# A change to a kernel

A Trainium2 kernel in Tile. Each change is traced through the code before it is run; then its result is given, and at the end why.

## The inputs

From the reference program:

~~~python
kernel_name = 'mk_gnn_preln_d1_gnn_r8_ca77dd'
_drawn_inputs = setup_inputs
def setup_inputs(seed: int=0):
    np.random.seed(seed)
    _w = jnp.asarray
    def _rec_inputs():
        import jax
        import jax.numpy as jnp
        _gk = jax.random.key(seed)
        x = -0.000202 + 1 * jax.random.normal(jax.random.fold_in(_gk, 1), (6250, 128), jnp.float32)
        src = jax.random.randint(jax.random.fold_in(_gk, 2), (200000,), 0, 6250, jnp.int32)
        dst = jnp.minimum((6250 * jax.random.uniform(jax.random.fold_in(_gk, 3), (200000,)) ** 2.0).astype(jnp.int32), 49999)
        _o = jnp.argsort(dst, stable=True)
        src = src[_o]
        dst = dst[_o]
        edge_attr_20 = jax.random.uniform(jax.random.fold_in(_gk, 11), (200000, 20), jnp.float32, 0.0, 1)
        edge_weight1 = jax.random.uniform(jax.random.fold_in(_gk, 13), (200000, 1), jnp.float32, 0.0, 1)
        return (x, src, dst, edge_attr_20, edge_weight1)
    x, src, dst, edge_attr_20, edge_weight1 = _rec_inputs()
    def _L0_gnn_setup():
        import jax, jax.numpy as jnp
        import numpy as np
        N_ATOMS = 6250
        N_PAIRS = 200000
        F = 128
        NF = 128
        RBF = 20
        LOG2 = float(np.log(2.0))
        def shifted_softplus(x):
            return jax.nn.softplus(x) - LOG2
        key = jax.random.key(seed)
        ks = jax.random.split(key, 12)
        inv = lambda n: 1.0 / np.sqrt(n)
        return {'atomic_embedding': jax.random.normal(ks[0], (N_ATOMS, F), jnp.float32), 'pair_indices': jax.random.randint(ks[1], (2, N_PAIRS), 0, N_ATOMS, jnp.int32), 'f_ij': jax.random.uniform(ks[2], (N_PAIRS, RBF), jnp.float32), 'f_ij_cutoff': jax.random.uniform(ks[3], (N_PAIRS, 1), jnp.float32), 'W_in': jax.random.normal(ks[4], (F, NF), jnp.float32) * inv(F), 'W_f1': jax.random.normal(ks[5], (RBF, NF), jnp.float32) * inv(RBF), 'b_f1': jnp.zeros((NF,), jnp.float32), 'W_f2': jax.random.normal(ks[6], (NF, NF), jnp.float32) * inv(NF), 'b_f2': jnp.zeros((NF,), jnp.float32), 'W_o1': jax.random.normal(ks[7], (NF, F), jnp.float32) * inv(NF), 'b_o1': jnp.zeros((F,), jnp.float32), 'W_o2': jax.random.normal(ks[8], (F, F), jnp.float32) * inv(F), 'b_o2': jnp.zeros((F,), jnp.float32)}
    _L0_gnn_all = _L0_gnn_setup()
    _L0_gnn_in = {k: v for k, v in _L0_gnn_all.items() if k in ('W_in', 'W_f1', 'b_f1', 'W_f2', 'b_f2', 'W_o1', 'b_o1', 'W_o2', 'b_o2')}
    del _L0_gnn_all
    return {'x': x, 'src': src, 'dst': dst, 'edge_attr_20': edge_attr_20, 'edge_weight1': edge_weight1, 'L0_gnn_W_in': _L0_gnn_in['W_in'], 'L0_gnn_W_f1': _L0_gnn_in['W_f1'], 'L0_gnn_b_f1': _L0_gnn_in['b_f1'], 'L0_gnn_W_f2': _L0_gnn_in['W_f2'], 'L0_gnn_b_f2': _L0_gnn_in['b_f2'], 'L0_gnn_W_o1': _L0_gnn_in['W_o1'], 'L0_gnn_b_o1': _L0_gnn_in['b_o1'], 'L0_gnn_W_o2': _L0_gnn_in['W_o2'], 'L0_gnn_b_o2': _L0_gnn_in['b_o2']}
def setup_inputs(seed=0):
    import zlib
    import numpy as np
    out = dict(_drawn_inputs(seed))
    spreads = {'L0_gnn_b_f1': (0.0, 0.1),
     'L0_gnn_b_f2': (0.0, 0.1),
     'L0_gnn_b_o1': (0.0, 0.1),
     'L0_gnn_b_o2': (0.0, 0.1)}
    factors = {}
    for name, (base, spread) in spreads.items():
        noise = np.random.default_rng([zlib.crc32(name.encode()), seed]).standard_normal(out[name].shape)
        drawn = base * np.exp(spread * noise) if base else spread * noise
        out[name] = jnp.asarray(drawn.astype(out[name].dtype))
    for name, factor in factors.items():
        out[name] = (out[name] * factor).astype(out[name].dtype)
    return out
~~~

## The kernel

This version passes the check below. Parts that the changes do not touch are left out, as marked.

~~~python
from contextlib import ExitStack
import concourse.bass as bass
import concourse.tile as tile
from concourse import mybir
from concourse._compat import with_exitstack
F32 = mybir.dt.float32
BF16 = mybir.dt.bfloat16
I32 = mybir.dt.int32
I16 = mybir.dt.int16
F16 = mybir.dt.float16
AF = mybir.ActivationFunctionType
ALU = mybir.AluOpType
AX = mybir.AxisListType
PSUM = bass.MemoryType.PSUM
DRAM = bass.MemoryType.DRAM
SP = mybir.EngineType.SP
EPS = 1e-5
P = 128
SC = 1024
SEG = 512
GRP = 16
CAP = 32
OVC = 64
SLOTS = GRP * CAP + OVC
MP0 = 5
MPGAPS = (3, 2, 3)
MPEND = 4
RND = 6
RKQ = 8
# ... lines 30 to 36 stand in the diff
@with_exitstack
def tile_gnn(ctx: ExitStack, tc: tile.TileContext, x, fB, cT, srcT, srcr, dstr, win_, wf1, wf2, bias, bo1c, wo1,
             wo2, consts, ident, out, n_edges):
    nc = tc.nc
    N = out.shape[0]
    NP = x.shape[0]
    NB, RB, BE = fB.shape
    EP = NB * BE
    KF = 6 * RB
    K1 = KF + 3
    FE = RB * BE // P
    NSC = EP // SC
    HALF = NSC // 2
    spread = big(NSC)
    NCH = -(-n_edges // P)
    NQ = -(-NCH // 4)
    NPT = NP // P
    groups = node_groups(NP)
    tgroups = [(g * 512, min(4, (NP - g * 512) // P)) for g in range(-(-NP // 512))]
    NG = len(groups)
    caps = base_caps(NP, NSC)
    ACC_R = NP + P
    ZR = 10 if ACC_R % 10 == 0 else 1
    K1_END, K2_END, K3_END = 2, 8, 140
    Z2, Z3 = [0,0,1,1,2,2,3,3,4,4], [5+2*j for j in range(10)]
    CE = min(128, EP // P)
    GN = NP // GRP
    mpq = sorted_quads(NQ)
    mpi = {q: n for n, q in enumerate(mpq)}
    units = unit_its(mpq)
    plain = {q: n for n, q in enumerate(q for q in range(NQ) if q not in mpi)}
    scat = [0] * (NQ + 12)
    for q in range(NQ):
        if q not in mpi:
            scat[q + 3] += min(4, NCH - 4 * q)
    for q in mpq[1::2]:
        scat[q + 10] += 1
    RET = max(120, sum(scat) - 64)
    ret_at = min(i for i in range(len(scat)) if sum(scat[:i + 1]) >= RET)
    cp = ctx.enter_context(tc.tile_pool(name="cp", bufs=1))
    dp = ctx.enter_context(tc.tile_pool(name="dp", bufs=1, space=DRAM))
    edge = ctx.enter_context(ExitStack())
    ld = edge.enter_context(tc.tile_pool(name="ld", bufs=3))
    wk = edge.enter_context(tc.tile_pool(name="wk", bufs=2))
    sp_ = edge.enter_context(tc.tile_pool(name="sp", bufs=5))
    ps = edge.enter_context(tc.tile_pool(name="ps", bufs=2, space=PSUM))
    accs = []
    for k in range(NACC):
        a_ = dp.tile([ACC_R, P], F32, name=f"acc{k}")
        accs.append(a_)
    tab = dp.tile([NP * 3, P], BF16, name="tab")
    reld = dp.tile([NSC, SC], BF16, name="reld")
    src16 = dp.tile([NSC, SC], I16, name="src16")
    fsd = dp.tile([NB, 6, RB * BE], BF16, name="fsd")
    dropd = dp.tile([P, EP // P], BF16, name="dropd")
    con = cp.tile([P, 16], F32, name="con")
    loads = {}
    st = {}
    fst = {}
    idt = cp.tile([P, P], F32, name="idt")
    x_sb = cp.tile([P, NPT, P], F32, name="x_sb")
# ... lines 98 to 104 stand in the diff
    srcT_sb = cp.tile([P, EP // P], I16, name="srcT_sb")
    cT_sb = cp.tile([P, EP // P], F32, name="cT_sb")
    wo1_sb = cp.tile([P, P], F32, name="wo1_sb")
    wo2_sb = cp.tile([P, P], F32, name="wo2_sb")
    accT = cp.tile([P, NP], F32, name="accT")
    zero = accT[:, :ACC_R // ZR]
    iot = cp.tile([P, SLOTS], F16, name="iot")
    tri = cp.tile([P, P], BF16, name="tri")
    onesb = cp.tile([P, P], BF16, name="onesb")
    onesf = cp.tile([P, P], F32, name="onesf")
    thr = cp.tile([P, GRP - 1], F32, name="thr")
    ge = cp.tile([P, 4 * RKQ, GRP + 1], BF16, name="ge")
    dropT = cp.tile([P, EP // P], BF16, name="dropT")
    mos = []
    for i in range(2):
        mo_ = cp.tile([P, 132], F32, name=f"mo{i}")
        mos.append(mo_)
    rowid = con[:, 0:1]
    wgt = con[:, 1:2]
    wgt2 = con[:, 2:3]
    trash = con[:, 3:4]
    half = con[:, 4:5]
    lane = con[:, 13:14]
    def zero_piece(eng, k, j, parts=1):
        v = accs[k].rearrange("(p t) f -> p (t f)", p=P).rearrange("p (r e) -> r p e", r=ZR)
        w = ACC_R // ZR // parts
        for h in range(parts):
            eng.dma_start(v[j][:, h * w:(h + 1) * w], zero[:, :w])
    def xt_load(g):
        o, T = groups[g]
        nc.sync.dma_start(x_sb[:, o // P:o // P + T], x[o:o + T * P, :].rearrange("(t p) f -> p t f", p=P))
    pst = {}
    def prep_stat(g):
        o, T = groups[g]
        bn = wk.tile([P, 4, 6], F32, tag="bn", name="bn", bufs=1)
        mv = wk.tile([P, 4, 2], F32, tag="mv", name="mv", bufs=1)
        for t in range(T):
            nc.vector.bn_stats(bn[:, t], x_sb[:, o // P + t])
        for t in range(T):
            nc.vector.bn_aggr(mv[:, t], bn[:, t])
        var = wk.tile([P, 4], F32, tag="var", name="var", bufs=1)
        nc.vector.tensor_scalar(var[:, :T], mv[:, :T, 1], EPS, None, op0=ALU.add)
        pst[g] = {"mv": mv, "var": var}
    def prep_rs0(g):
        T = groups[g][1]
        r0 = wk.tile([P, 4], F32, tag="r0", name="r0", bufs=1)
        nc.scalar.activation(r0[:, :T], pst[g]["var"][:, :T], AF.Ln)
        nc.scalar.activation(r0[:, :T], r0[:, :T], AF.Exp, scale=-0.5)
        pst[g]["r0"] = r0
    def prep_norm(g):
# ... lines 155 to 162 left out
        for t in range(T):
            nc.vector.tensor_scalar(xn[:, t], x_sb[:, o // P + t], pst[g]["mv"][:, t, 0:1], rs[:, t:t + 1],
                                    op0=ALU.subtract, op1=ALU.mult)
        pst[g]["xn"] = xn
    def prep_tp(g):
        T = groups[g][1]
        hps = ps.tile([P, 4, P], F32, tag="B", name="hps", bufs=4)
# ... lines 170 to 177 left out
    def prep_mm(g):
        T = groups[g][1]
        xps = ps.tile([P, 4, P], F32, tag="B", name="xps", bufs=4)
# ... lines 181 to 186 left out
        nc.scalar.copy(x3[:, :T, 0], pst[g]["xs"][:, :T])
        pst[g]["x3"] = x3
    def prep_rm(g):
        T = groups[g][1]
        rm = wk.tile([P, 4, P], F32, tag="rm", name="rm", bufs=1)
        nc.vector.tensor_tensor(rm[:, :T], pst[g]["xs"][:, :T], pst[g]["x3"][:, :T, 0], op=ALU.subtract)
        pst[g]["rm"] = rm
    def prep_x2(g):
        T = groups[g][1]
        nc.scalar.copy(pst[g]["x3"][:, :T, 1], pst[g]["rm"][:, :T])
    def prep_x3(g):
        o, T = groups[g]
        w = T * P
        x3 = pst[g]["x3"]
        nc.vector.tensor_tensor(x3[:, :T, 2], pst[g]["rm"][:, :T], x3[:, :T, 1], op=ALU.subtract)
        tab_write(g)
    def tab_write(g):
        o, T = groups[g]
        nc.sync.dma_start(tab[o * 3:(o + T * P) * 3, :].rearrange("(t p k) f -> p t k f", t=T, k=3),
                          pst[g]["x3"][:, :T])
        del pst[g]
    def fb_load(b):
        t_ = ld.tile([P, FE], F32, tag="fb", name="fb", bufs=2)
        nc.sync.dma_start(t_, fB[b].rearrange("r e -> (r e)").rearrange("(p e) -> p e", p=P))
        fst[b] = {"f": t_}
    def fb_1(b):
        f3 = wk.tile([P, 3, FE], BF16, tag="f3", name="f3", bufs=2)
        nc.scalar.copy(f3[:, 0], fst[b]["f"])
        fst[b]["f3"] = f3
    def fb_2(b):
        fr = wk.tile([P, FE], F32, tag="fr", name="fr", bufs=1)
        nc.vector.tensor_tensor(fr, fst[b]["f"], fst[b]["f3"][:, 0], op=ALU.subtract)
        fst[b]["fr"] = fr
    def fb_3(b):
        nc.scalar.copy(fst[b]["f3"][:, 1], fst[b]["fr"])
    def fb_4(b):
        f3 = fst[b]["f3"]
        nc.vector.tensor_tensor(f3[:, 2], fst[b]["fr"], f3[:, 1], op=ALU.subtract)
        v = fsd[b].rearrange("g (p e) -> p g e", p=P)
        nc.sync.dma_start(v[:, 0:3], f3[:, 0:1].to_broadcast([P, 3, FE]))
        nc.sync.dma_start(v[:, 3:5], f3[:, 1:2].to_broadcast([P, 2, FE]))
        nc.sync.dma_start(v[:, 5:6], f3[:, 2:3])
        del fst[b]
    def load_sc(s):
        n = min(SC, NQ * SEG - s * SC)
        pp, hh, nh = s % HALF, s // HALF, n // SEG
        top = caps[s]
        ft = fts[s % len(fts)]
        b, o = s * SC // BE, s * SC % BE
# ... lines 236 to 249 stand in the diff
        j = q % 2
        z = ps.tile([P, 512], F32, tag="A", name="z", bufs=4)
        nc.tensor.matmul(z, ws, ft[:K1, j * SEG:(j + 1) * SEG], start=True, stop=True)
        st.setdefault(q, {})["z"] = z
    def s1_exp(q):
        e = wk.tile([P, 512], F32, tag="e", name="e")
        nc.scalar.activation(e, st[q]["z"], AF.Abs)
        nc.scalar.activation(e, e, AF.Exp, scale=-1.0)
        st[q]["e"] = e
    def s1_ln(q):
        e = st[q]["e"]
        nc.scalar.activation(e, e, AF.Ln, bias=half, scale=0.5)
        st[q]["l"] = e
# ... lines 263 to 270 stand in the diff
            return
        sb = loads[q // 2][1]
        j = q % 2
        eq = wk.tile([P, 4, P], F32, tag="eq", name="eq")
        nc.vector.tensor_tensor(eq, sb[:, j * SEG:(j + 1) * SEG].rearrange("p (c i) -> p c i", c=4),
                                srcT_sb[:, q * 4:q * 4 + 4].unsqueeze(2).to_broadcast([P, 4, P]), op=ALU.is_equal)
        st[q]["eq"] = eq
    def s1_guard(q):
        a = wk.tile([P, 512], F32, tag="a", name="a")
        nc.vector.scalar_tensor_tensor(a, st[q]["z"], 0.0, st[q]["l"], op0=ALU.max, op1=ALU.add)
        st[q]["a"] = a
    def nchunks(q):
        return min(4, NCH - 4 * q)
    def s2_pe_x(q):
# ... lines 285 to 300 stand in the diff
            nc.scalar.mul(xc[:, c, :], st[q]["xg"][:, c, :], cT_sb[:, 4 * q + c:4 * q + c + 1])
        st[q]["xc"] = xc
    def s2_m(q):
        m = part_new(q) if q in mpi else ms[plain[q] % 2]
        nc.vector.tensor_tensor(m[:, :, :P], st[q]["W"], st[q]["xc"], op=ALU.mult)
        st[q]["m"] = m
    def s3_pe(q):
        if q in mpi:
            return
        m = st[q]["m"]
        st[q]["p"] = []
        for h in range(2):
            pp = ps.tile([P, 2, 256], F32, tag="B", name="pp", bufs=4)
            for c in range(2):
                k = 2 * h + c
                nc.tensor.matmul(pp[:, c, :129], st[q]["eq"][:, k, :], m[:, k, :129], start=True, stop=True)
            st[q]["p"].append(pp)
    def s3_copy(q, h):
        if q in mpi:
            return
        if h == 0:
            st[q]["s"] = sp_.tile([P, 4, 132], F32, tag="s", name="s")
        nc.scalar.copy(st[q]["s"][:, 2 * h:2 * h + 2, :129], st[q]["p"][h][:, :, :129])
    def s3_idx(q):
        if q in mpi:
            return
        s = st[q]["s"]
        jf = sp_.tile([P, 4], F32, tag="jf", name="jf")
        if late.get("jg") != q // 8:
            late["jg"] = q // 8
            late["jd"] = sp_.tile([P, 32], F32, tag="jd", name="jd", bufs=2)
            q8 = q // 8 * 32
            n8 = min(32, EP // P - q8)
            nc.vector.tensor_scalar(late["jd"][:, :n8], srcT_sb[:, q8:q8 + n8], trash, None, op0=ALU.subtract)
        jd = late["jd"][:, 4 * (q % 8):4 * (q % 8) + 4]
        ji = sp_.tile([P, 4], I32, tag="ji", name="ji")
        nc.vector.scalar_tensor_tensor(jf, s[:, :, 128], wgt2, jd, op0=ALU.is_lt, op1=ALU.mult)
        nc.vector.tensor_scalar(ji, jf, trash, None, op0=ALU.add)
        st[q]["ji"] = ji
    def acc_of(k):
        if k < K1_END:
            return 0
        if k < K2_END:
            return k % 2
        if k < K3_END:
            return k % 3
        if k < RET:
            return k % 4
        return 1 + k % 3
    sc_n = [0]
    def scatter(s, ji):
        k = acc_of(sc_n[0])
        sc_n[0] += 1
        nc.gpsimd.indirect_dma_start(out=accs[k][:, :], out_offset=bass.IndirectOffsetOnAxis(ap=ji, axis=0), in_=s,
# ... lines 355 to 357 left out
    def quad_cols(t, q, d, n):
        v = t[:, 4 * q:4 * (q + d * (n - 1)) + 4]
        return v if n == 1 else bass.AP(v.tensor, v.offset, [v.ap[0], [4 * d, n], [1, 4]])
    def rank_group(r):
# ... lines 362 to 369 left out
        nc.vector.tensor_tensor(ge[:, :nc4, 1:GRP], srcf.unsqueeze(2).to_broadcast(n),
                                thr.unsqueeze(1).to_broadcast(n), op=ALU.is_ge)
        G = wk.tile([P, 4 * RKQ, GRP], BF16, tag="G", name="G", bufs=1)
        nc.vector.tensor_tensor(G[:, :nc4], ge[:, :nc4, :GRP], ge[:, :nc4, 1:], op=ALU.subtract)
# ... lines 374 to 381 left out
    def before_me(ps_t, src, w):
# ... lines 383 to 386 left out
        for k in range(1, 4):
            nc.tensor.matmul(o[:, :, k * w:], onesb, v[:, :, :(4 - k) * w], start=False, stop=(k == 3))
    def rank_count(r):
        n = rk[r]["n"]
        t = ps.tile([P, 512], F32, tag="B", name="rkp", bufs=4)
        before_me(t[:, :n * GRP], rk[r]["G"].rearrange("p x g -> p (x g)"), GRP)
        rk[r]["ps"] = t
    def rank_own(r):
        n = rk[r]["n"]
        pr = wk.tile([P, 4 * RKQ, GRP], F32, tag="pr", name="pr", bufs=1)[:, :n]
        nc.vector.tensor_tensor(pr, rk[r]["ps"][:, :n * GRP].rearrange("p (x g) -> p x g", g=GRP), rk[r]["G"],
# ... lines 398 to 403 left out
    def rank_over(r):
        t = ps.tile([P, 512], F32, tag="B", name="rko", bufs=4)
        before_me(t[:, :rk[r]["n"]], rk[r]["ov"], 1)
        rk[r]["po"] = t
    def rank_slot(r):
# ... lines 409 to 415 left out
        nc.vector.scalar_tensor_tensor(tn, po, float(GRP * CAP), a, op0=ALU.add, op1=ALU.subtract)
# ... lines 417 to 425 left out
    def perm_oh(q):
        r, j = divmod(mpi[q], RKQ)
        pm = wk.tile([P, 4, SLOTS], BF16, tag="pm", name="pm")
        for c in range(4):
            nc.vector.tensor_scalar(pm[:, c], iot[:, :SLOTS], rk[r]["pos"][:, 4 * j + c:4 * j + c + 1], None,
                                    op0=ALU.is_equal)
# ... lines 432 to 437 left out
    def part_rem(q, k):
        pt = mp[q]["pt"]
        a = pt[:, :, (k - 1) * P:k * P]
        nc.vector.tensor_tensor(pt[:, :, k * P:(k + 1) * P], a, high(a), op=ALU.subtract)
        if k == 1:
            r, j = divmod(mpi[q], RKQ)
            nc.vector.tensor_copy(pt[:, :, 3 * P:PW], rk[r]["ext"][:, 4 * j:4 * j + 4])
        else:
            del st[q]
    def permute(q, s):
        t = ps.tile([P, 512], F32, tag="B", name="pq", bufs=4)
# ... lines 449 to 452 left out
    def perm_out(q, s):
        a, b = divmod(s, 2)
# ... lines 455 to 457 left out
    def perm_loc(q, a):
        lo = wk.tile([P, 2], F32, tag=f"lo{a}", name="lo", bufs=RND + 2 + 2 * a)
        nc.vector.tensor_scalar(lo, mp[q]["ms", a][:, :, 3 * P], float(GN // 2), None, op0=ALU.add)
        mp[q]["lo", a] = lo
    def over_pe(q):
        h = mpi[q] % 2 * OVC
        t = ps.tile([P, 512], F32, tag="B", name="po", bufs=4)
# ... lines 465 to 483 left out
    def over_row(q):
        t = ps.tile([P, 512], F32, tag="B", name="orow", bufs=4)
        nc.tensor.matmul(t[:, :P], onesf, mp[q]["dg"], start=True, stop=True)
        mp[q]["row"] = t
    def over_eq(q):
        eq = wk.tile([P, P], F32, tag="oeq", name="oeq", bufs=1)
        nc.vector.tensor_scalar(eq, mp[q].pop("row")[:, :P], mp[q]["so"], None, op0=ALU.is_equal)
        mp[q]["eq"] = eq
    def over_sum(q):
        t = ps.tile([P, 512], F32, tag="B", name="osum", bufs=4)
# ... lines 494 to 499 left out
    def over_ji(q):
        s, so = mp[q]["os"], mp[q]["so"]
        jd = sp_.tile([P, 2], F32, tag="ojd", name="ojd", bufs=2)
        nc.vector.tensor_scalar(jd[:, 0:1], so, float(GN // 2), trash, op0=ALU.add, op1=ALU.subtract)
        nc.vector.scalar_tensor_tensor(jd[:, 1:2], s[:, P + 2:P + 3], wgt2, jd[:, 0:1], op0=ALU.is_lt, op1=ALU.mult)
        ji = sp_.tile([P, 1], I32, tag="oji", name="oji", bufs=2)
# ... lines 506 to 509 left out
    def unit_oh(r, s):
        for q in mpq[r * RND:(r + 1) * RND]:
            so = wk.tile([P, GN], BF16, tag="so", name="so", bufs=RND)
            nc.vector.tensor_scalar(so, iot[:, :GN], mp[q]["lo", s // 2][:, s % 2:s % 2 + 1], None, op0=ALU.is_equal)
            mp[q]["oh"] = so
    un = {}
    def unit_pe(r, s):
        ts = []
        for g in range(4):
            t = ps.tile([P, 512], F32, tag="B", name="un", bufs=4)
            ts.append(t)
        qs = mpq[r * RND:(r + 1) * RND]
        for q in qs:
            for k in range(3):
                for g in range(4):
                    v = slice(g * CAP, (g + 1) * CAP)
                    nc.tensor.matmul(ts[g][:, :GN], mp[q]["ms", s // 2][v, s % 2, k * P:(k + 1) * P], mp[q]["oh"][v],
                                     start=(q == qs[0] and k == 0), stop=(q == qs[-1] and k == 2))
        un[r, s] = ts
    def unit_evac(r, s):
        for g, t in enumerate(un.pop((r, s))):
            o = (4 * s + g) * GN
            v = accT[:, o:o + GN]
            if r == 0:
                nc.vector.tensor_copy(v, t[:, :GN])
            else:
                nc.vector.tensor_tensor(v, t[:, :GN], v, op=ALU.add)
    def s3_scatter(q):
        if q in mpi:
            return
        for c in range(nchunks(q)):
            scatter(st[q]["s"][:, c, :P], st[q]["ji"][:, c:c + 1])
        del st[q]
    idx = {}
    late = {}
    def load_idx(s, lo, hi, tag, **kw):
        dst_sb = wk.tile([HALF, hi - lo], I32, tag=tag, name="dst_sb", **kw)
        nc.sync.dma_start(dst_sb, dstr[s * HALF:(s + 1) * HALF, lo:hi])
        src_i = wk.tile([HALF, hi - lo], I32, tag=tag, name="src_i", **kw)
        nc.sync.dma_start(src_i, srcr[s * HALF:(s + 1) * HALF, lo:hi])
        idx[s, lo] = (dst_sb, src_i)
    def src_cols(a, b):
        t_ = wk.tile([P, b - a], I32, tag="f3", name="srci", bufs=2)
        nc.sync.dma_start(t_, srcT[:, a:b])
        late["srci"] = t_
    def src_narrow(a, b, eng):
        eng.tensor_copy(srcT_sb[:, a:b], late["srci"])
    def src_cast(s, lo, hi, eng, tag, **kw):
        s16 = wk.tile([HALF, hi - lo], I16, tag=tag, name="s16", **kw)
        eng.tensor_copy(s16, idx[s, lo][1])
        nc.sync.dma_start(src16[s * HALF:(s + 1) * HALF, lo:hi], s16)
    with tc.manual_schedule():
        nc.scalar.preload_act_table_set("natural_log_exp_and_others")
        nc.gpsimd.memset(zero, 0.0)
        for j in range(ZR * 4 // 10):
            zero_piece(nc.gpsimd, 0, j)
        fts = []
        for i in range(3):
            ft_ = cp.tile([P, SC], BF16, name=f"ft{i}")
            fts.append(ft_)
            nc.gpsimd.memset(ft_[96:P, :], 1.0)
        nc.gpsimd.iota(iot, pattern=[[1, SLOTS]], base=0, channel_multiplier=0, allow_small_or_imprecise_dtypes=True)
        xt_load(0)
        nc.scalar.dma_start(con, consts)
        fb_load(0)
        nc.scalar.dma_start(idt, ident)
        load_idx(0, 0, SC, "pm")
        nc.sync.dma_start(win_sb, win_)
        nc.sync.dma_start(w1f, wf1)
# ... lines 579 to 590 stand in the diff
        nc.vector.memset(dropT, 0.0)
        nc.vector.memset(ge[:, :, 0:1], 1.0)
        nc.vector.memset(ge[:, :, GRP:], 0.0)
        nc.vector.tensor_scalar(tri, iot[:, :P], lane, None, op0=ALU.is_gt)
        nc.vector.tensor_scalar(thr, iot[:, 1:GRP], float(GN), None, op0=ALU.mult)
        def split3(dst, src, rows, c0, tag):
            p = wk.tile([rows, 3, P], BF16, tag="e", name=f"{tag}_parts")
            r = wk.tile([rows, P], F32, tag="xc", name=f"{tag}_rem")
            nc.vector.tensor_copy(p[:, 0], src)
            nc.vector.tensor_tensor(r, src, p[:, 0], op=ALU.subtract)
            nc.vector.tensor_copy(p[:, 1], r)
            nc.vector.tensor_tensor(p[:, 2], r, p[:, 1], op=ALU.subtract)
            nc.vector.tensor_scalar(dst, p[:, 0], con[:rows, c0:c0 + 1], None, op0=ALU.mult)
            for k in range(1, 3):
                nc.vector.scalar_tensor_tensor(dst, p[:, k], con[:rows, c0 + k:c0 + k + 1], dst, op0=ALU.mult,
# ... lines 606 to 618 stand in the diff
            return rel_f
        def rel_ext(k, rel_f):
            nc.vector.tensor_reduce(ext[:, k:k + 1], rel_f, axis=AX.X, op=ALU.max)
            nc.vector.tensor_reduce(ext[:, 3 + k:4 + k], rel_f, axis=AX.X, op=ALU.min)
        prep_stat(0)
        prep_rs0(0)
        fb_1(0)
        prep_norm(0)
        prep_tp(0)
        fb_2(0)
        prep_relu(0)
        prep_mm(0)
        fb_3(0)
        fb_4(0)
        rel0 = rel(0, 0, SC, "pt")
        prep_x1(0)
        prep_rm(0)
        prep_x2(0)
        prep_x3(0)
        src_cast(0, 0, SC, nc.gpsimd, "pt")
# ... lines 639 to 649 stand in the diff
        for i in range(2):
            m_ = cp.tile([P, 4, 132], F32, name=f"m{i}")
            nc.vector.tensor_copy(m_[:, :, 128:129], wgt.unsqueeze(1).to_broadcast([P, 4, 1]))
            ms.append(m_)
        for mo_ in mos:
            nc.vector.tensor_copy(mo_[:, P + 2:P + 3], wgt)
        if NQ > 2:
            load_sc(1)
        if NB > 1:
            fb_load(1)
        for j in range(ZR):
            zero_piece(nc.sync, 1, j)
        hooks = {}
        def at(i, point, fn, *a):
            hooks.setdefault((i, point), []).append((fn, a))
        def run(i, point):
            for fn, a in hooks.pop((i, point), []):
                fn(*a)
        def late_cols():
            nc.sync.dma_start(cT_sb[:, CE:], cT[:, CE:])
        at(1 if spread else 0, "D2", rel_ext, 0, rel0)
        if CE < EP // P:
            at(7, "L", late_cols)
            w = -(-(EP // P - CE) // 2)
            for i, a, b in ((11, CE, CE + w), (13, CE + w, EP // P)):
                at(i, "L", src_cols, a, b)
                at(i + 1, "D2", src_narrow, a, b, nc.vector)
        def half_load(k):
            t_ = wk.tile([HALF, 2, SEG], I32, tag="pm", name="half")
            v = slice(k * SEG, (k + 1) * SEG)
            nc.sync.dma_start(t_[:, 0], dstr[HALF:2 * HALF, v])
            nc.sync.dma_start(t_[:, 1], srcr[HALF:2 * HALF, v])
            idx[1, k * SEG] = (t_[:, 0], t_[:, 1])
        def half_piece(k):
            lo, hi = k * SEG, (k + 1) * SEG
            r = rel(1, lo, hi, "x3", bufs=1)
            src_cast(1, lo, hi, nc.vector, "h", bufs=1)
            rel_ext(1 + k, r)
        for k in range(2):
            at(k + 1 if spread else 0, "L", half_load, k)
            at(2 * k + 3 if spread else 0, "D2", half_piece, k)
        for j in range(ZR):
            at(Z2[j] if spread else 0, "L", zero_piece, nc.sync, 2, j)
        for j in range(ZR):
            at(Z3[j] if spread else 0, "L", zero_piece, nc.sync, 3, j)
        for g in range(1, NG):
            if not spread:
                xt_load(g)
                for fn in (prep_stat, prep_rs0, prep_norm, prep_tp, prep_relu, prep_mm, prep_x1, prep_rm, prep_x2,
                           prep_x3):
# ... lines 700 to 723 left out
        def late_loads():
            nc.sync.dma_start(bo2b, bias[1:2, :].to_broadcast([P, P]))
# ... lines 726 to 728 left out
        def late_bias():
            nc.vector.tensor_scalar(nbo1, bo1_sb, -1.0, None, op0=ALU.mult)
            bb = wk.tile([P, 4, P], F32, tag="rm", name="bb", bufs=1)
            nc.vector.tensor_copy(bb[:, 0], bo1_sb.to_broadcast([P, P]))
            bps = ps.tile([P, 4, P], F32, tag="B", name="bps", bufs=4)
# ... lines 734 to 742 left out
        def r0_tp(g):
            T = tgroups[g][1]
            tp = ps.tile([P, 4, P], F32, tag="B", name="rtp", bufs=4)
# ... lines 746 to 753 left out
        def x_bias(t):
            n = min(4, NPT - t)
            v = x_sb[:, t:t + n]
            nc.vector.tensor_tensor(v, v, bo2b.unsqueeze(1).to_broadcast([P, n, P]),
# ... lines 758 to 849 left out
    dmax = cp.tile([P, 1], F32, name="dmax")
    nc.vector.tensor_reduce(dmax, dropT, axis=AX.X, op=ALU.max)
    flagf = cp.tile([HALF, 6], F32, name="flagf")
    nc.vector.tensor_scalar(flagf[:, 0:3], ext[:, 0:3], float(WIN), None, op0=ALU.is_ge)
    nc.vector.tensor_scalar(flagf[:, 3:6], ext[:, 3:6], 0.0, None, op0=ALU.is_lt)
    fps = ps.tile([1, 8], F32, tag="A", name="fps", bufs=4)
    nc.tensor.matmul(fps[:, 0:6], onesc[:HALF], flagf, start=True, stop=True)
    nc.tensor.matmul(fps[:, 6:7], onesc, dmax, start=True, stop=True)
    flag1 = cp.tile([1, 1], F32, name="flag1")
    nc.vector.tensor_reduce(flag1, fps[:, 0:7], axis=AX.X, op=ALU.max)
    flagi = cp.tile([1, 1], I32, name="flagi")
    nc.vector.tensor_scalar(flagi, flag1, 0.0, float(NCH), op0=ALU.is_gt, op1=ALU.mult)
    trips = nc.values_load(flagi, min_val=0, max_val=NCH, skip_runtime_bounds_check_because="0 or the number of chunks")
    with tc.For_i(0, trips, 1) as ci:
        dcol = wk.tile([P, 1], I32, bufs=1, tag="dcol", name="dcol")
        nc.sync.dma_start(dcol, dstr.rearrange("s (e o) -> (s e) o", o=1)[bass.ds(ci * P, P), :])
        rcol = wk.tile([P, 1], BF16, bufs=1, tag="rcol", name="rcol")
        nc.sync.dma_start(rcol, reld.rearrange("s (e o) -> (s e) o", o=1)[bass.ds(ci * P, P), :])
        scol = wk.tile([P, 1], I32, bufs=1, tag="scol", name="scol")
        nc.sync.dma_start(scol, srcr.rearrange("s (e o) -> (s e) o", o=1)[bass.ds(ci * P, P), :])
        ccol = wk.tile([P, 1], F32, bufs=1, tag="ccol", name="ccol")
        nc.sync.dma_start(ccol, cT[:, bass.ds(ci, 1)])
        xcol = wk.tile([P, 1], BF16, bufs=1, tag="xcol", name="xcol")
        nc.sync.dma_start(xcol, dropd[:, bass.ds(ci, 1)])
        sb = wk.tile([P, P], I32, bufs=1, tag="oeq", name="fsb")
        nc.sync.dma_start(sb, srcr.rearrange("s e -> (s e)")[bass.ds(ci * P, P)].unsqueeze(0).to_broadcast([P, P]))
        ft = wk.tile([P, P], BF16, tag="oh", name="fft")
        nc.vector.memset(ft[96:P, :], 1.0)
        fsel = fsd.rearrange("b g (r e) -> b (g r) e", r=RB)
        nc.sync.dma_start(ft[:KF, :], fsel[bass.ds(ci // (BE // P), 1), :, bass.ds((ci % (BE // P)) * P, P)]
                          .rearrange("o m e -> (o m) e"))
        x3 = wk.tile([P, 3, P], BF16, tag="pt", name="fx3")
        nc.gpsimd.indirect_dma_start(out=x3.rearrange("p k f -> p (k f)"), out_offset=None,
                                     in_=tab.rearrange("(n k) f -> n (k f)", k=3),
                                     in_offset=bass.IndirectOffsetOnAxis(ap=dcol[:, 0:1], axis=0))
        ok = wk.tile([P, 4], F32, bufs=1, tag="ok", name="ok")
        nc.vector.tensor_scalar(ok[:, 0:1], rcol, float(WIN), None, op0=ALU.is_ge)
        nc.vector.tensor_scalar(ok[:, 1:2], rcol, 0.0, None, op0=ALU.is_lt)
        nc.vector.tensor_tensor(ok[:, 2:3], ok[:, 0:1], ok[:, 1:2], op=ALU.add)
        nc.vector.scalar_tensor_tensor(ok[:, 3:4], ok[:, 2:3], xcol, ccol, op0=ALU.max, op1=ALU.mult)
        xw = wk.tile([P, P], F32, bufs=1, tag="rm", name="fxw")
        nc.vector.tensor_tensor(xw, x3[:, 0], x3[:, 1], op=ALU.add)
        nc.vector.tensor_tensor(xw, xw, x3[:, 2], op=ALU.add)
        z = ps.tile([P, P], F32, tag="A", name="fz", bufs=4)
        nc.tensor.matmul(z, ws, ft[:K1, :], start=True, stop=True)
        e = wk.tile([P, P], F32, tag="e", name="fe")
        nc.scalar.activation(e, z, AF.Abs)
        nc.scalar.activation(e, e, AF.Exp, scale=-1.0)
        nc.scalar.activation(e, e, AF.Ln, bias=half, scale=0.5)
# ... lines 899 to 905 stand in the diff
        nc.vector.scalar_tensor_tensor(m[:, :P], W, ok[:, 3:4], xw, op0=ALU.mult, op1=ALU.mult)
        eq = wk.tile([P, P], F32, tag="eq", name="feq")
        nc.vector.tensor_tensor(eq, sb, scol.to_broadcast([P, P]), op=ALU.is_equal)
        pp = ps.tile([P, 132], F32, tag="B", name="fpp", bufs=4)
        nc.tensor.matmul(pp[:, :129], eq, m[:, :129], start=True, stop=True)
        s = wk.tile([P, P], F32, bufs=1, tag="dg", name="fs")
        nc.scalar.copy(s, pp[:, :P])
        dlt = wk.tile([P, 2], F32, bufs=1, tag="dlt", name="dlt")
        nc.vector.tensor_scalar(dlt[:, 0:1], scol, trash, None, op0=ALU.subtract)
        nc.vector.scalar_tensor_tensor(dlt[:, 1:2], pp[:, 128:129], wgt2, dlt[:, 0:1], op0=ALU.is_lt, op1=ALU.mult)
        ji = wk.tile([P, 1], I32, bufs=1, tag="fji", name="fji")
        nc.vector.tensor_scalar(ji, dlt[:, 1:2], trash, None, op0=ALU.add)
        nc.gpsimd.indirect_dma_start(out=accs[1][:, :], out_offset=bass.IndirectOffsetOnAxis(ap=ji[:, 0:1], axis=0),
                                     in_=s, in_offset=None, compute_op=ALU.add)
    edge.close()
    la = ctx.enter_context(tc.tile_pool(name="la", bufs=TAIL_AHEAD + 2))
    tk = ctx.enter_context(tc.tile_pool(name="tk", bufs=3))
    pt = ctx.enter_context(tc.tile_pool(name="pt", bufs=2, space=PSUM))
    with tc.manual_schedule():
        tl = {}
        TG = len(tgroups)
        def t_load(g, k):
            o, T = tgroups[g]
            t_ = la.tile([P, 4, P], F32, tag=f"a{k}", name="ta_in")
            nc.sync.dma_start(t_[:, :T], accs[k][o:o + T * P, :].rearrange("(t p) f -> p t f", p=P))
            tl.setdefault(g, {})[k] = t_
        def t_sum1(g):
            T = tgroups[g][1]
            a2 = tl[g][2]
            nc.gpsimd.tensor_tensor(a2[:, :T], a2[:, :T], tl[g][3][:, :T], op=ALU.add)
        def t_sum2(g):
            T = tgroups[g][1]
            a1 = tl[g][1]
            eng = nc.vector if g % 2 else nc.gpsimd
            eng.tensor_tensor(a1[:, :T], a1[:, :T], tl[g][2][:, :T], op=ALU.add)
        def t_tp(g):
            tp = pt.tile([P, 4, P], F32, tag="tp", name="tp")
            for t in range(tgroups[g][1]):
                nc.tensor.transpose(tp[:, t, :], tl[g][1][:, t, :], idt)
            tl[g]["tp"] = tp
        def t_cp(g):
            o, w = tgroups[g][0], tgroups[g][1] * P
            oT = tk.tile([P, 512], F32, tag="oT", name="oT")
            nc.vector.tensor_tensor(oT[:, :w], tl[g]["tp"].rearrange("p t f -> p (t f)")[:, :w], accT[:, o:o + w],
                                    op=ALU.add)
            tl[g]["oT"] = oT
        def t_z(g):
            w = tgroups[g][1] * P
            z = pt.tile([P, 512], F32, tag="z", name="tz", bufs=4)
            nc.tensor.matmul(z[:, :w], wo1_sb, tl[g]["oT"][:, :w], start=True, stop=True)
            tl[g]["z"] = z
        def t_ln(g):
# ... lines 958 to 960 left out
            nc.scalar.activation(e[:, :w], z[:, :w], AF.Abs, bias=bo1_sb)
            nc.scalar.activation(e[:, :w], e[:, :w], AF.Exp, scale=-1.0)
            l = tk.tile([P, 512], F32, tag="l", name="tl")
            nc.scalar.activation(l[:, :w], e[:, :w], AF.Ln, bias=half, scale=0.5)
# ... lines 965 to 1021 left out
def clear(i, busy, n=1):
    while any(i + k in busy for k in range(n)):
        i += 1
    return i
def runs(qs):
    out, k = [], 0
    while k < len(qs):
        n, d = 1, qs[k + 1] - qs[k] if k + 1 < len(qs) else 1
        while k + n < len(qs) and qs[k + n] == qs[k] + n * d:
            n += 1
        out.append((k, qs[k], d, n))
        k += n
    return out
def node_groups(n):
    first = min(EARLY_N, n)
    return [(0, first // P)] + [(o, min(2, (n - o) // P)) for o in range(first, n, 256)]
def big(n_sc):
    return n_sc >= 64
def prep_start(g):
    busy = unit_its(sorted_quads(4 * PREP_GAP * (g + 8)))
    return clear(7 + PREP_GAP * (g - 1), busy, 2) - 1
def base_caps(n, n_sc):
    groups = node_groups(n)
    caps = []
    for s in range(n_sc):
        ready = n
        if big(n_sc) or s < 2:
            for g in range(1, len(groups)):
                if prep_start(g) + 3 >= 2 * s - 4:
                    ready = groups[g][0]
                    break
        caps.append(ready - WIN)
    return caps
def _layout(inputs):
    import numpy as np
    p = "L0_gnn_"
    x = np.asarray(inputs["x"])
    src, dst = np.asarray(inputs["src"]), np.asarray(inputs["dst"])
    f, c = np.asarray(inputs["edge_attr_20"]), np.asarray(inputs["edge_weight1"])
    n, e = x.shape[0], src.shape[0]
    rb = f.shape[1]
    be = 4 * SC
    np_ = -(-n // P) * P
    ep = -(-e // be) * be
    pad = ep - e
    xp = np.pad(x, ((0, np_ - n), (0, 0)))
    fp = np.pad(f, ((0, pad), (0, 0)))
    srcp = np.pad(src, (0, pad))
    dstp = np.pad(dst, (0, pad), mode="edge")
    n_sc = ep // SC
# ... lines 1072 to 1078 stand in the diff
    con[:, 4] = 0.5
    con[:, 13] = lane
    con[:n_sc // 2, 5] = caps[:n_sc // 2]
    con[:n_sc // 2, 6] = caps[n_sc // 2:]
    part = np.array([0, 1, 2, 0, 1, 0])
# ... lines 1084 to 1090 stand in the diff
        "x": xp,
        "fB": fp.reshape(-1, be, rb).transpose(0, 2, 1),
        "cT": np.pad(c[:, 0], (0, pad)).reshape(-1, P).T,
        "srcT": srcp.reshape(-1, P).T,
        "srcr": srcp.reshape(-1, SC),
        "dstr": dstp.reshape(-1, SC),
        "win": np.asarray(inputs[p + "W_in"]),
        "wf1": np.concatenate([wf1] * 6 + [bf1[None]] * 3, 0),
        "wf2": np.asarray(inputs[p + "W_f2"]),
        "bias": np.stack([np.asarray(inputs[p + "b_f2"]), np.asarray(inputs[p + "b_o2"])]),
        "bo1": np.asarray(inputs[p + "b_o1"]).reshape(-1, 1),
        "wo1": np.asarray(inputs[p + "W_o1"]),
        "wo2": np.asarray(inputs[p + "W_o2"]),
        "consts": con,
        "ident": idt,
    }
def kernel(**inputs):
    import numpy as np
    import concourse.bacc as bacc
    from concourse.bass_utils import run_bass_kernel_spmd
    n_nodes, n_edges = inputs["x"].shape[0], inputs["src"].shape[0]
    nc = bacc.Bacc("TRN2", target_bir_lowering=False, num_devices=1)
    arrays, args = {}, []
    for name, a in _layout(inputs).items():
        a = np.ascontiguousarray(a)
        arrays[f"in_{name}_dram"] = a
        args.append(nc.dram_tensor(f"in_{name}_dram", a.shape, mybir.dt.from_np(a.dtype), kind="ExternalInput").ap())
    args.append(nc.dram_tensor("out_0_dram", (n_nodes, P), F32, kind="ExternalOutput").ap())
    with tile.TileContext(nc) as tc:
        tile_gnn(tc, *args, n_edges)
    r = run_bass_kernel_spmd(nc, [arrays], core_ids=[0])
    return r.results[0]["out_0_dram"]
~~~

## The check

Each version is built for the chip and then run in the instruction-level simulator with its race detector on. The run must end, and the outputs must be finite and agree with the reference within bounds. A version can fail by a data race, a semaphore race, a deadlock, NaN or inf, wrong values, a read of memory that it has not written, or a refusal by the build. The simulator fills memory that was never written with NaN and refuses most reads of bytes that still belong to an earlier tile. Tile gives a tile its slot at its first write; tiles of one tag take their slots in the order in which the code first writes them, while other ready work may be reordered; a deadlock over slots is found when the kernel is built.

## Change 1, to the kernel above

~~~diff
--- before.py
+++ after.py
@@ -30,7 +30,8 @@
 PW = 386
 PREP_GAP = 9
 TAIL_AHEAD = 5
-WIN = 42
+WIN = 21
+HB = 64
 NR = 3 * WIN
 NACC = 4
 EARLY_N = 256
@@ -98,7 +99,7 @@
     win_sb = cp.tile([P, P], F32, name="win_sb")
     w1f = wk.tile([K1, P], F32, tag="a", name="w1f")
     w2 = cp.tile([P, P], F32, name="w2")
-    bf = cp.tile([3, P], F32, name="bf")
+    bf = cp.tile([P, P], F32, name="bf")
     bo2b = cp.tile([P, P], F32, name="bo2b")
     bo1_sb = cp.tile([P, 1], F32, name="bo1_sb")
     nbo1 = cp.tile([P, 1], F32, name="nbo1")
@@ -236,14 +237,16 @@
         nc.sync.dma_start(ft[:KF, :n], fsd[b].rearrange("g (r e) -> (g r) e", r=RB)[:, o:o + n])
         sb = ld.tile([P, SC], I16, tag="sb", name="sb")
         nc.sync.dma_start(sb[:, :n], src16[s:s + 1, :n].to_broadcast([P, n]))
-        rb = ld.tile([NR, SC], BF16, tag="rb", name="rb")
-        nc.sync.dma_start(rb[:, :n], reld[s:s + 1, :n].to_broadcast([NR, n]))
-        wn = ld.tile([NR, 2, P], BF16, tag="wn", name="wn")
+        rb = ld.tile([P, SEG], BF16, tag="rb", name="rb")
+        for j in range(nh):
+            nc.sync.dma_start(rb[j * HB:(j + 1) * HB], reld[s:s + 1, j * SEG:(j + 1) * SEG].to_broadcast([HB, SEG]))
+        wn = ld.tile([P, 4, P], BF16, tag="wn", name="wn")
         _, regs = nc.values_load_multi_w_load_instructions(
-            base_i[pp:pp + 1, hh, 0:nh], engines=[SP], min_val=0, max_val=top,
+            base_i[pp:pp + 1, hh, 0:4 * nh], engines=[SP], min_val=0, max_val=top,
             skip_runtime_bounds_check_because="clamped on the chip to [0, top]")
-        for j in range(nh):
-            nc.sync.dma_start(wn[:, j, :], tab[bass.ds(regs[j] * 3, NR), :])
+        for k in range(4 * nh):
+            j, c = divmod(k, 4)
+            nc.sync.dma_start(wn[j * HB:j * HB + NR, c, :], tab[bass.ds(regs[k] * 3, NR), :])
         loads[s] = (ft, sb, rb, wn)
     def s1_pe(q):
         ft = loads[q // 2][0]
@@ -263,8 +266,9 @@
     def s1_oh(q):
         rb = loads[q // 2][2]
         j = q % 2
-        oh = wk.tile([NR, 512], BF16, tag="oh", name="oh")
-        nc.vector.tensor_scalar(oh, rb[:, j * SEG:(j + 1) * SEG], rowid[:NR], None, op0=ALU.is_equal)
+        oh = wk.tile([P, 512], BF16, tag="oh", name="oh")
+        v = slice(j * HB, (j + 1) * HB)
+        nc.vector.tensor_scalar(oh[v], rb[v], rowid[v], None, op0=ALU.is_equal)
         st[q]["oh"] = oh
     def s1_eq(q):
         if q in mpi:
@@ -285,16 +289,19 @@
         wn = loads[q // 2][3]
         j = q % 2
         xg = ps.tile([P, 4, P], F32, tag="A", name="xg", bufs=4)
+        W = ps.tile([P, 4, P], F32, tag="A", name="W", bufs=4)
+        a, b = j * HB, (1 - j) * HB
+        nc.tensor.matmul(W.rearrange("p c f -> p (c f)"), onesb[b:b + HB],
+                         b2rep[b:b + HB].rearrange("k c f -> k (c f)"), start=True, stop=False)
         for c in range(4):
-            nc.tensor.matmul(xg[:, c, :], st[q]["oh"][:, c * P:(c + 1) * P], wn[:, j, :], start=True, stop=True)
+            nc.tensor.matmul(xg[:, c, :], st[q]["oh"][a:a + NR, c * P:(c + 1) * P], wn[a:a + NR, c, :],
+                             start=True, stop=True)
         st[q]["xg"] = xg
+        st[q]["W"] = W
     def s2_pe_w(q):
-        W = ps.tile([P, 4, P], F32, tag="A", name="W", bufs=4)
-        nc.tensor.matmul(W.rearrange("p c f -> p (c f)"), ones3, b2rep.rearrange("k c f -> k (c f)"),
-                         start=True, stop=False)
+        W = st[q]["W"]
         for c in range(4):
             nc.tensor.matmul(W[:, c, :], st[q]["a"][:, c * P:(c + 1) * P], w2, start=False, stop=(c == 3))
-        st[q]["W"] = W
     def s2_copy(q):
         xc = wk.tile([P, 4, P], F32, tag="xc", name="xc")
         for c in range(4):
@@ -579,12 +586,13 @@
         src_cols(0, CE)
         src_narrow(0, CE, nc.gpsimd)
         nc.sync.dma_start(w2, wf2)
-        nc.sync.dma_start(bf, bias[0:1, :].to_broadcast([3, P]))
+        nc.vector.memset(bf, 0.0)
+        for b in (0, HB):
+            nc.sync.dma_start(bf[b:b + 3], bias[0:1, :].to_broadcast([3, P]))
         nc.sync.dma_start(cT_sb[:, :CE], cT[:, :CE])
-        base_i = cp.tile([HALF, 2, 2], I32, name="base_i")
+        base_i = cp.tile([HALF, 2, SC // P], I32, name="base_i")
         ext = cp.tile([HALF, 6], F32, name="ext")
         onesc = cp.tile([P, 1], F32, name="onesc")
-        ones3 = cp.tile([3, P], BF16, name="ones3")
         nc.vector.memset(onesc, 1.0)
         nc.vector.memset(onesb, 1.0)
         nc.vector.memset(onesf, 1.0)
@@ -606,13 +614,13 @@
                                                op1=ALU.add)
         def rel(s, lo, hi, tag, **kw):
             dst_sb = idx[s, lo][0]
-            k0, k1 = lo // SEG, hi // SEG
+            k0, k1 = lo // P, hi // P
             b_ = base_i[:, s, k0:k1]
-            nc.vector.tensor_scalar(b_, dst_sb[:, ::SEG], con[:HALF, 5 + s:6 + s], 0.0, op0=ALU.min, op1=ALU.max)
+            nc.vector.tensor_scalar(b_, dst_sb[:, ::P], con[:HALF, 5 + s:6 + s], 0.0, op0=ALU.min, op1=ALU.max)
             rel_f = wk.tile([HALF, hi - lo], F32, tag="f3", name="rel_f", bufs=2)
             nc.vector.tensor_tensor(
-                rel_f.rearrange("p (h e) -> p h e", e=SEG), dst_sb.rearrange("p (h e) -> p h e", e=SEG),
-                b_.unsqueeze(2).to_broadcast([HALF, k1 - k0, SEG]), op=ALU.subtract)
+                rel_f.rearrange("p (h e) -> p h e", e=P), dst_sb.rearrange("p (h e) -> p h e", e=P),
+                b_.unsqueeze(2).to_broadcast([HALF, k1 - k0, P]), op=ALU.subtract)
             rel_b = wk.tile([HALF, hi - lo], BF16, tag=tag, name="rel_b", **kw)
             nc.vector.tensor_scalar(rel_b, rel_f, 255.0, None, op0=ALU.min)
             nc.sync.dma_start(reld[s * HALF:(s + 1) * HALF, lo:hi], rel_b)
@@ -639,11 +647,10 @@
         ws = cp.tile([K1, P], BF16, name="ws")
         split3(ws, w1f, K1, 7, "w1")
         load_sc(0)
-        nc.vector.memset(ones3, 1.0)
-        b2p = cp.tile([3, P], BF16, name="b2p")
-        split3(b2p, bf, 3, 10, "b2")
-        b2rep = cp.tile([3, 4, P], BF16, name="b2rep")
-        nc.gpsimd.tensor_copy(b2rep, b2p.unsqueeze(1).to_broadcast([3, 4, P]))
+        b2p = cp.tile([P, P], BF16, name="b2p")
+        split3(b2p, bf, P, 10, "b2")
+        b2rep = cp.tile([P, 4, P], BF16, name="b2rep")
+        nc.gpsimd.tensor_copy(b2rep, b2p.unsqueeze(1).to_broadcast([P, 4, P]))
         for j in range(ZR * 4 // 10, ZR):
             zero_piece(nc.gpsimd, 0, j)
         ms = []
@@ -899,7 +906,7 @@
         a = wk.tile([P, P], F32, tag="a", name="fa")
         nc.vector.scalar_tensor_tensor(a, z, 0.0, e, op0=ALU.max, op1=ALU.add)
         W = ps.tile([P, P], F32, tag="A", name="fW", bufs=4)
-        nc.tensor.matmul(W, ones3, b2rep[:, 0, :], start=True, stop=False)
+        nc.tensor.matmul(W, onesb[HB:], b2rep[HB:, 0, :], start=True, stop=False)
         nc.tensor.matmul(W, a, w2, start=False, stop=True)
         m = wk.tile([P, 132], F32, tag="xc", name="fm")
         nc.vector.tensor_copy(m[:, 128:129], wgt)
@@ -1072,7 +1079,7 @@
     caps = np.array(base_caps(np_, n_sc), np.float32)
     lane = np.arange(P)
     con = np.zeros((P, 16), np.float32)
-    con[:, 0] = lane // 3
+    con[:, 0] = lane % HB // 3
     con[:, 1] = np.power(3.0, 63.0 - lane)
     con[:, 2] = 2.0 * con[:, 1]
     con[:, 3] = np_ + lane
@@ -1084,7 +1091,7 @@
     for r in range(6 * rb + 3):
         con[r, 7 + (part[r // rb] if r < 6 * rb else r - 6 * rb)] = 1.0
     for r in range(3):
-        con[r, 10 + r] = 1.0
+        con[r, 10 + r] = con[HB + r, 10 + r] = 1.0
     idt = np.eye(P).astype(np.float32)
     wf1, bf1 = np.asarray(inputs[p + "W_f1"]), np.asarray(inputs[p + "b_f1"])
     return {
~~~

### Trace

1. Hunks in order.
- Constants: WIN 42→21, so NR 126→63; new HB=64.
- `bf` [3,P]→[P,P].
- `load_sc`: `rb` [126,1024]→[128,512], filled by two DMAs into halves. `wn` [126,2,128]→[128,4,128], filled by 4·nh DMAs from 4·nh registers.
- `s1_oh`: `oh` [P,512], only half `v` is written.
- `s2_pe_x`: allocates W (tag A), puts the bias matmul there and uses row slices. `s2_pe_w` keeps only the four accumulating matmuls.
- `bf` memset plus two bias DMAs; `base_i` [98,2,8]; `ones3` removed.
- `rel`: step P instead of SEG.
- `b2p`, `b2rep` on 128 partitions.
- Fallback bias matmul: `onesb[HB:]`, `b2rep[HB:,0,:]`.
- `con` columns 0 and 10..12.

2. Sizes. NP=6272, EP=49·4096=200704, NSC=196, HALF=98, NCH=1563, NQ=391. Growth in SBUF per partition: `wn` 512→1024 B over 3 buffers, +1536; `rb` 2048→1024 B over 3, −3072; `base_i` +48; `ones3` gone. `bf`, `b2p`, `b2rep` and `oh` keep their free size. The total shrinks, so space is no issue.

3. Do the bases in `rel` cover the right columns? First call rel(0,0,1024): k0=0, k1=8, `dst_sb[:, ::P]` has 8 columns, `b_` is [98,8], and the subtraction is [98,8,128] on both sides. Half piece k=1: lo=512, hi=1024, k0=4, k1=8, and `t_[:,0]` has 512 columns, so `::P` gives 4. Both pieces together fill `base_i[:,1,0:8]`. The shapes agree, and every column that `load_sc` loads has a writer: rel(0) for hh=0, the two half pieces for hh=1.

4. Register loads and window rows. s=0: n=1024, nh=2, registers from `base_i[0:1,0,0:8]`. k=0..3 give j=0, c=0..3, into `wn[0:63,c]`; k=4..7 give j=1, into `wn[64:127,c]`. s=98: pp=0, hh=1. s=195: n=min(1024, 391·512−195·1024)=512, nh=1, four registers, `wn[0:63]` only; quad 390 has j=0, so the unwritten upper half is not read. Rows 63 and 127 of `wn` are never written; the matmul takes `wn[a:a+NR]`, 63 rows, and stops before them.

Bounds: the final cap is 6272−21=6251, and 6251·3+63=18816=NP·3, exactly the end of `tab`. With an earlier `ready`, the read ends at ready·3, inside what has been written by then. The larger number of loaded registers (8 against 2) meets no printed limit, and the Trainium skill does not say one; register reuse belongs to the builder.

5. Does a 21-node window hold 128 edges? dst=6250·u², sorted. Edges per node are lowest at the top, 200000/(2·6250)=16, so 128 edges span about 8 nodes; 21 nodes would hold about 336. If a chunk did exceed it, `ext >= WIN` sets the flag and the fallback adds the edges with rel≥21, while `oh` gives them zero in the main path. Coverage stays consistent because WIN is used in the flag and in `ok` alike. Early caps: s=0 has dst near 0, below 235, so no clamping matters.

6. One-hot. `con[:,0]=lane % HB // 3`: lane 0→0, lane 62→20, lane 63→21, lane 64→0, lane 126→20. A `tab` row is node·3+k, so row r of the window belongs to node base+r//3. Agreed on both halves. In `s1_oh`, `rb[v]`, `rowid[v]` and `oh[v]` all start at 0 or all at 64, so there are no mixed quadrants. `rb` columns are the 512 edges of half j: the DMA takes `reld[s, j*SEG:(j+1)*SEG]`. `oh[a:a+NR, c*P:(c+1)*P]` with `wn[..,c,:]` pairs chunk c with its own base. The unwritten half of `oh` is not read, since a=j·HB matches v.

7. Bias parts. `bf` is zeroed, then rows 0..2 and 64..66 take the bias; memset and DMAs overlap, so Tile orders them. The SP queue waits only on a DVE memset that itself needs nothing from SP, so no cycle. `split3(b2p, bf, P, 10)` multiplies part k by `con[:,10+k]`: row 0/64 keeps part 0, row 1/65 part 1, row 2/66 part 2, all others 0. Its scratch tiles [128,3,128] bf16 (768 B, tag e) and [128,128] F32 (512 B, tag xc) fit slots of 2048 B. `onesb[b:b+64]` as stationary with `b2rep[b:b+64]` sums exactly the three parts for either b. `onesb` is memset before its first use in this path, and the fallback uses rows 64..127 with the same sum. No reference to `ones3` remains in the printed lines.

8. Operand legality on TensorE. j=0: xg has K=63 at partition 0, bias K=64 at 64; j=1 swaps. Both operands of each matmul share the start partition, as the Trainium skill's TensorE page asks of a tile position. Outputs start at PSUM partition 0, M=128, at most 512 columns, one bank. Legal.

9. Do row tiles collide in PSUM? The PSUM page warns that different row tiles may not write one bank at the same time. The bias matmul writes W's bank from rows b..b+63; the four xg matmuls come from rows a..a+62 and write xg's bank. The tiles are separate, each [P,4,P] F32=2048 B, a full bank. The next write to W is K=128, using all rows, those of the bias matmul included, so it is not a disjoint row tile; four xg matmuls stand between in the main path. In the fallback it follows directly, but still shares rows 64..127. Those writes therefore accumulate in queue order. The TensorE page adds that matmuls start and complete in program order. No collision found.

10. Accumulation flags. The bias has start=True over all 512 columns and 128 partitions; the four later ones have start=False, each on its own 128 columns. No other start=True reaches W's bank between, since xg and z hold their own slots. The sum is right.

11. Slots of tag A: z, xg, W over 4 buffers. W is now first written before `a(q)` is needed, so it lives longer. Can PE stall forever on it? If the order is z(q+1), xg(q), W(q), then W(q) takes the slot of xg(q−1), released by `s2_copy(q−1)`, and xg(q) takes z(q)'s slot, released by `s1_guard(q)`, which does not need xg(q). If z follows W, z takes W(q−1)'s slot, released by `s2_m(q−1)`, whose inputs are earlier. Neither order makes a cycle at short look-ahead. The call order stands in lines left out, so this stays a residual risk.

12. Weighing. No fault is certain on the printed lines. The residual risks are slot order for tag A and eight registers per load. The riskiest new access is the PE read of half-filled `oh` and `wn`; it is closed by `st[q]["oh"][a:a + NR, ...]` and `wn[a:a + NR, c, :]` against `v = slice(j * HB, (j + 1) * HB)` and `wn[j * HB:j * HB + NR, c, :]`. The forecast is a pass.

Verdict before the run: it passes the check (chance of passing: 77 in 100).

### Result

The version passed the check.

## Why change 1 passed

A near version failed with a data race:

~~~text
PsumBankConflict: PSUM bank conflict (core 0): PE WRITE(W_384) and the earlier PE WRITE(W_384) both use PSUM bank 6, partitions 0-31, and nothing orders them: the earlier instruction is PE instruction #10 and engine PE is only synchronized with PE instructions through #4. PSUM collision: two Tensor Engine matmuls from different row tiles (stationary operands at SBUF partitions 64 and 0, tiling mode 32x128) write the same PSUM bank quadrant (partitions 0-127 and 0-127) without ordering. The PE array runs different row tiles of one tiling mode concurrently; on trn2 this is NRT error 1004 (PSUM_COLLISION) at 4 or more fp32 columns per matmul and silently wrong sums at 1-2 columns.
[cut]
~~~

From that version to this one (the hunks that bear on the fault; 4 others are left out):

~~~diff
--- before.py
+++ after.py
@@ -238,9 +238,8 @@
         sb = ld.tile([P, SC], I16, tag="sb", name="sb")
         nc.sync.dma_start(sb[:, :n], src16[s:s + 1, :n].to_broadcast([P, n]))
-        rb = ld.tile([P, 2, 2 * P], BF16, tag="rb", name="rb")
-        rv = reld[s:s + 1, :n].rearrange("o (j h e) -> o j h e", h=2, e=2 * P)
-        for h in range(2):
-            nc.sync.dma_start(rb[h * HB:(h + 1) * HB, :nh], rv[:, :, h].to_broadcast([HB, nh, 2 * P]))
-        wn = ld.tile([P, 2, 2, P], BF16, tag="wn", name="wn")
+        rb = ld.tile([P, SEG], BF16, tag="rb", name="rb")
+        for j in range(nh):
+            nc.sync.dma_start(rb[j * HB:(j + 1) * HB], reld[s:s + 1, j * SEG:(j + 1) * SEG].to_broadcast([HB, SEG]))
+        wn = ld.tile([P, 4, P], BF16, tag="wn", name="wn")
         _, regs = nc.values_load_multi_w_load_instructions(
             base_i[pp:pp + 1, hh, 0:4 * nh], engines=[SP], min_val=0, max_val=top,
@@ -248,6 +247,5 @@
         for k in range(4 * nh):
             j, c = divmod(k, 4)
-            h = c // 2 * HB
-            nc.sync.dma_start(wn[h:h + NR, j, c % 2, :], tab[bass.ds(regs[k] * 3, NR), :])
+            nc.sync.dma_start(wn[j * HB:j * HB + NR, c, :], tab[bass.ds(regs[k] * 3, NR), :])
         loads[s] = (ft, sb, rb, wn)
     def s1_pe(q):
@@ -269,6 +267,7 @@
         rb = loads[q // 2][2]
         j = q % 2
-        oh = wk.tile([P, 2 * P], BF16, tag="oh", name="oh")
-        nc.vector.tensor_scalar(oh, rb[:, j], rowid, None, op0=ALU.is_equal)
+        oh = wk.tile([P, 512], BF16, tag="oh", name="oh")
+        v = slice(j * HB, (j + 1) * HB)
+        nc.vector.tensor_scalar(oh[v], rb[v], rowid[v], None, op0=ALU.is_equal)
         st[q]["oh"] = oh
     def s1_eq(q):
@@ -292,12 +291,10 @@
         xg = ps.tile([P, 4, P], F32, tag="A", name="xg", bufs=4)
         W = ps.tile([P, 4, P], F32, tag="A", name="W", bufs=4)
-        oh = st[q]["oh"]
-        for h in range(2):
-            o, b = h * HB, (1 - h) * HB
-            nc.tensor.matmul(W[:, 2 * h:2 * h + 2].rearrange("p c f -> p (c f)"), ones3[b:b + 3],
-                             b2rep[b:b + 3].rearrange("k c f -> k (c f)"), start=(h == 0), stop=False)
-            for c in range(2):
-                nc.tensor.matmul(xg[:, 2 * h + c, :], oh[o:o + NR, c * P:(c + 1) * P], wn[o:o + NR, j, c, :],
-                                 start=True, stop=True)
+        a, b = j * HB, (1 - j) * HB
+        nc.tensor.matmul(W.rearrange("p c f -> p (c f)"), onesb[b:b + HB],
+                         b2rep[b:b + HB].rearrange("k c f -> k (c f)"), start=True, stop=False)
+        for c in range(4):
+            nc.tensor.matmul(xg[:, c, :], st[q]["oh"][a:a + NR, c * P:(c + 1) * P], wn[a:a + NR, c, :],
+                             start=True, stop=True)
         st[q]["xg"] = xg
         st[q]["W"] = W
~~~

The riskiest place is PSUM: the change gives `s2_pe_x` stationary operands on two row halves. The rule, from the PSUM skill page and the message alike, is that different row tiles of one tiling mode may not write the same bank quadrant unordered.

Here `a, b = j * HB, (1 - j) * HB` fixes both halves per quad. All four `xg` matmuls read rows from `a`; `W` gets one bias matmul from `b`. `xg` and `W` are each 4·128·4 = 2048 B, a full bank, so the two row halves write different banks. The next writers of `W` contract over 128 rows, which include the bias rows.

The near version looped `for h in range(2)`: `ones3[b:b + 3]` with b=64, then b=0, both into `W`. That is the message's pair: `W_384` twice, stationary operands at partitions 64 and 0, mode 32x128. Its `xg` matmuls also took `oh[o:o + NR]` from 0 and then 64 into one `xg` bank; that is likely a second instance, not named by the message. Putting the split on `j` instead of on chunk pairs removes both.

The simulator pass does not settle the chip (not run); the skill page's rule supports it there.

The trace in hindsight. Step 9 decided it: it asked which row tiles write each bank, and found the `xg` matmuls on one half, the single bias matmul on the other, and separate banks. One step is false in a detail: step 11 puts the first write of `xg` before that of `W`, but `s2_pe_x` issues the bias matmul into `W` before any `xg` matmul, so `W` takes its slot first. With `z(q+1)` ahead of them, as step 11 supposes, the slots of `z(q)`, `xg(q-1)` and `W(q-1)` are released by `s1_guard(q)`, `s2_copy(q-1)` and `s2_m(q-1)`, none of which needs `W(q)` or `xg(q)`; its conclusion of no cycle stands. Recounted: 391·512 − 195·1024 = 512, 6251·3 + 63 = 18816, and `wn` +1536 B against `rb` −3072 B all hold.

Step 12 names the half-filled `oh` and `wn` as the riskiest access, though the near run shows that the row tiles were. Step 11 rested on a call order in left-out lines; the pass settles its slot doubt. The build's acceptance settles the doubt in step 4 over eight registers per load.

To carry over. When a change puts matmul operands on different partition halves of fewer than 128 rows, list for each PSUM bank the start partitions of every matmul that writes it: two disjoint row tiles of one tiling mode in one bank quadrant need ordering, even when both accumulate into one tile.
